# A change to a kernel

A Trainium2 kernel in raw Bass. Each change is traced through the code before it is run; then its result is given, and at the end why.

## The inputs

From the reference program:

~~~python
kernel_name = 'mk_gnn_preln_d2_gnn_r8_15b216'
~~~

The reference program's inputs, by name, type and shape:

~~~text
x: float32 [12500, 128]
src: int32 [400000]
dst: int32 [400000]
edge_attr_64: float32 [400000, 64]
edge_type_8: int32 [400000]
edge_weight1: float32 [400000, 1]
L0_gnn_We1: float32 [320, 32]
L0_gnn_be1: float32 [32]
L0_gnn_We2: float32 [32, 128]
L0_gnn_be2: float32 [128]
L0_gnn_Wn1: float32 [256, 64]
L0_gnn_bn1: float32 [64]
L0_gnn_Wn2: float32 [64, 128]
L0_gnn_bn2: float32 [128]
L1_gnn_W: float32 [8, 128, 128]
L1_gnn_b: float32 [8, 128]
~~~

## The kernel

This version passes the check below. Parts that the changes do not touch are left out, as marked.

~~~python
import concourse.bass as bass
from concourse import mybir
from contextlib import ExitStack
def gnn_two_layers(nc, x, src_t, dst_t, etype_t, weight_t, dst_c, edge_cols,
                   we1, be1, we2, be2, wn1, bn1, wn2, bn2, w_rel, b_rel, out):
    f32, bf16, i32, u32 = mybir.dt.float32, mybir.dt.bfloat16, mybir.dt.int32, mybir.dt.uint32
    ALU, ACT, AX = mybir.AluOpType, mybir.ActivationFunctionType, mybir.AxisListType
    ds = bass.ds
    P = 128
    NPAD, D = x.shape
    TPG = 7
    NG = NPAD // (P * TPG)
    NTILE = NG * TPG
    TC = 4
    CH = TC * P
    NCH = src_t.shape[1] // TC
    NROW = dst_c.shape[0]
    NPAIR = NCH // 2
    SL = 4
    W = 32
    EA = edge_cols.shape[1] // 2
    H1 = we2.shape[0]
    H2 = wn2.shape[0]
    QR = H1 + H2
    R = w_rel.shape[0]
    MAXPASS = (NPAD + W - 1) // W
# ... lines 27 to 32 stand in the diff
    p_tab = nc.dram_tensor("p_tab", [NPAD, H1], f32).ap()
    qr_tab = nc.dram_tensor("qr_tab", [3, NPAD, QR], bf16).ap()
    h_tab = nc.dram_tensor("h_tab", [NPAD, D], f32).ap()
    base_d = nc.dram_tensor("base_d", [QP, QC], f32).ap()
    range_d = nc.dram_tensor("range_d", [QP, QC], f32).ap()
    ctx = ExitStack()
    with ctx:
        def sb(name, shape, dt=f32):
            return ctx.enter_context(nc.sbuf_tensor(name, shape, dt))
        def sem(name):
            return ctx.enter_context(nc.semaphore(name))
        def slot_sems(name, n=SL):
            return [sem(f"{name}{k}") for k in range(n)]
        w_node = sb("w_node", [P, P])
        bias_node = sb("bias_node", [P, P])
        w1_pair = sb("w1_pair", [P, 2, P])
        w2_tile = sb("w2_tile", [P, TC, P])
        wn1_msg = sb("wn1_msg", [P, H2])
        wn2_half = sb("wn2_half", [P, 2, P])
# ... lines 52 to 55 left out
        ident = sb("ident", [P, P])
        fold_tiles = sb("fold_tiles", [P, W])
        iota_i = sb("iota_i", [P, W], i32)
        iota_f = sb("iota_f", [P, W])
        iota_key_i = sb("iota_key_i", [P, R, W], i32)
        iota_key = sb("iota_key", [P, R, W])
        row_i = sb("row_i", [3 * W, 1], i32)
# ... lines 63 to 75 left out
        res = sb("res", [P, NTILE, D])
# ... lines 77 to 85 left out
        pass_i = in_agg(MAXPASS, 1).bitcast(i32)
        pass_f = in_agg(MAXPASS, 1)
        x_in = sb("x_in", [P, 2, TPG, D])
        hT = sb("hT", [P, TPG * P])
        stats = sb("stats", [P, 2, TPG, 6])
        mv = sb("mv", [P, 2, TPG, 2])
# ... lines 92 to 104 left out
        def table_rows(first, n, dt=f32):
# ... lines 106 to 108 left out
        pqr = table_rows(0, P)
        qr_res = table_rows(P, QR)
        qr_hi, qr_mid, qr_lo = (table_rows(P + QR + k * QR // 2, QR, bf16) for k in range(3))
        ea = [in_shared("edges", TC * EA) for s in range(SL)]
        prow = [in_shared("edges", TC * H1).rearrange("p (t o) -> p t o", o=H1) for s in range(SL)]
        msg1_sb, msg2_sb = (in_shared("edges", CH) for _ in range(2))
        rows_place = sb("rows_place", [P, SL * TC * D])
        dst_wide = [rows_place[0:3 * W, s * CH:(s + 1) * CH].bitcast(i32) for s in range(SL)]
        rows = [rows_place[:, s * TC * D:(s + 1) * TC * D].rearrange("p (t d) -> p t d", d=D) for s in range(SL)]
        RW = R * W
        hot_rel = [shared[:, k * TC * RW:(k + 1) * TC * RW].rearrange("p (t n) -> p t n", n=RW) for k in range(2)]
        rel_sums = [x_in[:, k, :, :].rearrange("p j d -> p (j d)")[:, 0:2 * RW].rearrange("p (r c n) -> p r c n", r=R, c=2)
                    for k in range(2)]
        et_w = [sb(f"et_w{s}", [P, TC, R]) for s in range(SL)]
        w_sums = [sb(f"w_sums{k}", [R, 2, W]) for k in range(2)]
        offset = [sb(f"offset{k}", [P, 2 * TC]) for k in range(2)]
        key = [sb(f"key{k}", [P, 2 * TC]) for k in range(2)]
        idx = [sb(f"idx{s}", [P, TC], i32) for s in range(SL)]
        qr_w = [sb(f"qr_w{s}", [3 * W, QR], bf16) for s in range(SL)]
        hot = [sb(f"hot{s}", [P, TC, W]) for s in range(SL)]
        hotT = [sb(f"hotT{s}", [3 * W, CH], bf16) for s in range(2)]
# ... lines 130 to 135 stand in the diff
        node_consts_landed = sem("node_consts_landed")
        dst_landed = sem("dst_landed")
        dstf_landed = sem("dstf_landed")
        zeroed = sem("zeroed")
        ident_set = sem("ident_set")
        ramps_set = sem("ramps_set")
        fold_step = sem("fold_step")
        range_set = sem("range_set")
        range_stored = sem("range_stored")
        range_back = sem("range_back")
        prep_step, edges_set = sem("prep_step"), sem("edges_set")
        ids_landed, weight_landed = sem("ids_landed"), sem("weight_landed")
        passes_set = sem("passes_set")
        x_in_moved = slot_sems("x_in_moved", 2)
        stats_done, aggr_done, eps_added = sem("stats_done"), sem("aggr_done"), sem("eps_added")
        std_done, rstd_done, centred = sem("std_done"), sem("rstd_done"), sem("centred")
        h_done, res_done = sem("h_done"), slot_sems("res_done", 2)
        h_transposed, hT_copied = slot_sems("h_transposed", 2), sem("hT_copied")
        pqr_ready, pqr_biased = sem("pqr_ready"), sem("pqr_biased")
        hi_done, res1_done, mid_done = sem("hi_done"), sem("res1_done"), sem("mid_done")
        lo_done = sem("lo_done")
        p_stored, parts_stored = slot_sems("p_stored", 2), slot_sems("parts_stored", 2)
        agg_staged, agg_transposed = slot_sems("agg_staged", 2), slot_sems("agg_transposed", 2)
        mid_added, mid_centred = slot_sems("mid_added", 2), slot_sems("mid_centred", 2)
        mid_h_done = slot_sems("mid_h_done", 2)
        agg_cleared = sem("agg_cleared")
        out_stored = sem("out_stored")
        fin_even, fin_relu, fin_odd = sem("fin_even"), sem("fin_relu"), sem("fin_odd")
        pass_ready = sem("pass_ready")
        pass_step = sem("pass_step")
        idx_landed, ea_landed = slot_sems("idx_landed"), slot_sems("ea_landed")
        qr_landed, prow_landed = slot_sems("qr_landed"), slot_sems("prow_landed")
        dst_wide_landed = slot_sems("dst_wide_landed")
        h1_summed, h2_summed, hot_built = slot_sems("h1_summed"), slot_sems("h2_summed"), slot_sems("hot_built")
        msg1_summed, msg2_summed = sem("msg1_summed"), sem("msg2_summed")
        tiles_summed, chunk_summed = sem("tiles_summed"), sem("chunk_summed")
        h1_done, msg1_done, h2_done = sem("h1_done"), sem("msg1_done"), sem("h2_done")
        msg2_biased, msg2_done = sem("msg2_biased"), sem("msg2_done")
        tiles_copied, agg_added = sem("tiles_copied"), sem("agg_added")
        idx1_landed, rows_landed = slot_sems("idx1_landed"), slot_sems("rows_landed")
        offsets_set, keys_set, hot1_built = sem("offsets_set"), sem("keys_set"), slot_sems("hot1_built")
# ... lines 177 to 182 stand in the diff
            (w_node[:, H1:2 * H1], we1[D:2 * D, :]),
            (w_node[:, 2 * H1:P], wn1[0:D, :]),
        ]
        bias_node_parts = [
            (bias_node[:, H1:2 * H1], be1.partition_broadcast(P)),
            (bias_node[:, 2 * H1:P], bn1.partition_broadcast(P)),
        ]
        N_NODE_CONST = len(w_node_parts) + len(bias_node_parts)
        edge_consts = [
            (wn1_msg[:, :], wn1[D:2 * D, :]),
            (be2_col[:, :], be2.rearrange("(p o) -> p o", o=1)),
            (w_rel_sb[:, :, :], w_rel.rearrange("r f o -> f r o")),
            (b_rel_sb[:, :], b_rel),
        ] + [(bn2_rep[:, t * D:(t + 1) * D], bn2.partition_broadcast(P)) for t in range(TC)] + [
            (w1_pair[b * EA:(b + 1) * EA, q, (2 * q + b) * H1:(2 * q + b + 1) * H1], we1[2 * D:2 * D + EA, :])
            for q in range(2) for b in range(2)
        ] + [(w2_tile[j * H1:(j + 1) * H1, j, :], we2) for j in range(TC)] \
          + [(wn2_half[a * H2:(a + 1) * H2, a, :], wn2) for a in range(2)]
        N_CONST = len(edge_consts)
        MOVES = 16 * (NG // 2)
        HALVES = ((0, 4), (4, TPG))
        SLOT_USES = [(NCH - s + SL - 1) // SL for s in range(SL)]
        HALF_USES = [(NPAIR + 1) // 2, NPAIR // 2]
        class Chunk:
            def __init__(self, m, quad, u):
                self.m, self.slot, q = m, u % SL, quad + u // SL
                self.i = q * SL + self.slot
                self.turn = m * SLOT_USES[self.slot] + q
                self.n = m * NCH + self.i
        class Pair:
            def __init__(self, m, quad, u):
                quad, self.half = quad + u // 2, u % 2
                self.chunks = [Chunk(m, quad, 2 * self.half + k) for k in range(2)]
                self.turn = m * HALF_USES[self.half] + quad
                self.other_turn = m * HALF_USES[1 - self.half] + quad + self.half
                self.n = m * NPAIR + 2 * quad + self.half
                self.m, self.quad = m, quad
                self.tiles = ds((quad * SL + 2 * self.half) * TC, 2 * TC)
        def paired(m_, eng, step):
            L = (NPAIR - 2) // 2
            at = lambda i, quad=0: Pair(m_, quad + i // 2, i % 2)
            step(at(0), None, at(1))
            with eng.Fori(0, L) as quad:
                for i in range(1, 3):
                    step(at(i, quad), at(i - 1, quad), at(i + 1, quad))
# ... lines 228 to 233 stand in the diff
                self.i = it * 2 + b
                self.n = self.i + phase * NG
                self.turn = it + phase * (NG // 2)
        def lagged(eng, step, phase=0):
            L = (NG - 4) // 2
            at = lambda i, it=0: Group(it + i // 2, i % 2, phase)
            for i in range(3):
                step(at(i), at(i - 1) if i else None, at(i + 1))
            with eng.Fori(0, L) as it:
                for i in range(3, 5):
                    step(at(i, it), at(i - 1, it), at(i + 1, it))
            for i in range(2 * L + 3, NG):
                step(at(i), at(i - 1), at(i + 1) if i + 1 < NG else None)
            step(None, at(NG - 1), None)
        def all_groups(eng, step, phase=0):
            for b in range(2):
                step(Group(0, b, phase))
            with eng.Fori(1, NG // 2) as it:
                for b in range(2):
                    step(Group(it, b, phase))
        def wait_if(eng, semaphore, count):
            if not (isinstance(count, int) and count == 0):
                eng.wait_ge(semaphore, count)
        def all_chunks(eng, m, step):
            with eng.Fori(0, NCH // SL) as quad:
                for u in range(SL):
                    step(Chunk(m, quad, u))
            for u in range(NCH % SL):
                step(Chunk(m, NCH // SL, u))
        def pipelined(m_, eng, step):
            L = (NCH - 3) // SL
            at = lambda i, quad=0: Chunk(m_, quad + i // SL, i % SL)
# ... lines 266 to 273 left out
            step(None, None, at(NCH - 1), None)
        def all_free(eng, *semaphores):
            for semaphore in semaphores:
                eng.nop(nofuse=True).then_inc(semaphore, 1)
        def hold(eng):
            eng.nop(nofuse=True)
        def number_of_passes(eng):
            eng.wait_ge(passes_set, 1)
            return eng.value_load(passes_i[0:1, 0:1], min_val=1, max_val=MAXPASS)
        def window_start(eng, c):
            return eng.value_load(base_i[0:1, ds(c.i, 1)], min_val=0, max_val=TOP)
        def node_rows(t, group):
            return t[ds(group * (TPG * P), TPG * P), :].rearrange("(j p) d -> p j d", p=P)
        def wide(ap, n):
            p, a = ap.shape
            return ap.rearrange("p (a b) -> p a b", b=1).broadcast_to([p, a, n])
# ... lines 290 to 359 stand in the diff
                sp.dma_start(x_in[:, k.b, :, :], node_rows(x, k.i)).then_inc(x_in_moved[k.b], 16)
            load_x(Group(0, 0))
            load_x(Group(0, 1))
            for there, source in w_node_parts:
                sp.dma_start(there, source).then_inc(node_consts_landed, 16)
            sp.wait_ge(zeroed, 1)
            for there, source in bias_node_parts:
                sp.dma_start(there, source).then_inc(node_consts_landed, 16)
            sp.dma_start(dst_rows[:, :, :], dst_c.rearrange("(q k) e -> q k e", q=QP)).then_inc(dst_landed, 16)
            def store_tables(k):
                b = k.b
                sp.wait_ge(pqr_biased, 2 * k.n + 2)
                hold(sp)
                sp.dma_start(node_rows(p_tab, k.i), pqr[b][:, :, 0:H1]).then_inc(p_stored[b], 16)
                sp.wait_ge(lo_done, k.n + 1)
                hold(sp)
                for t, part in enumerate((qr_hi, qr_mid, qr_lo)):
                    sp.dma_start(node_rows(qr_tab[t], k.i), part[b][:, :, :]).then_inc(parts_stored[b], 16)
            def step(k, before):
                sp.wait_ge(res_done[k.b], k.turn + 1)
                hold(sp)
                load_x(Group(k.it + 1, k.b))
                if before:
                    store_tables(before)
            last = NG // 2 - 1
            step(Group(0, 0), None)
            sp.dma_start(dst_f[:, :].bitcast(i32), dst_t).then_inc(dstf_landed, 16)
            step(Group(0, 1), Group(0, 0))
            sp.wait_ge(zeroed, 4)
            for there, source in edge_consts[:N_CONST // 2]:
                sp.dma_start(there, source).then_inc(consts_landed, 16)
            step(Group(1, 0), Group(0, 1))
            for there, source in edge_consts[N_CONST // 2:]:
                sp.dma_start(there, source).then_inc(consts_landed, 16)
# ... lines 394 to 402 left out
            with sp.Fori(1, last - 1) as it:
                piece = ds(it * cols - cols, cols)
                step(Group(it, 1), Group(it, 0))
                sp.dma_start(et_key[:, piece].bitcast(i32), etype_t[:, piece]).then_inc(ids_landed, 16)
# ... lines 407 to 411 left out
            sp.wait_ge(parts_stored[0], 48 * (NG // 2))
            passes = number_of_passes(sp)
            def layer0_pass(m):
                sp.wait_ge(pass_ready, m + 1)
                hold(sp)
                def step(c):
                    s = c.slot
                    sp.wait_ge(h1_summed[s], c.turn + 1)
                    hold(sp)
                    sp.dma_start(idx[s][:, :], src_t[:, ds(c.i * TC, TC)]).then_inc(idx_landed[s], 16)
                    sp.dma_start(ea[s][:, :], edge_cols[ds(c.i, 1), :, :].rearrange("c p n -> (c p) n")).then_inc(ea_landed[s], 16)
                    sp.wait_ge(hot_built[s], c.turn + 1)
                    hold(sp)
                    sp.dma_start(dst_wide[s], dst_c[ds(c.i, 1), :].rearrange("c e -> (c e)").partition_broadcast(3 * W))\
                      .then_inc(dst_wide_landed[s], 16)
                    sp.wait_ge(parts_stored[1], 48 * (NG // 2))
                    start = window_start(sp, c)
                    sp.wait_ge(h2_summed[s], c.turn + 1)
                    hold(sp)
                    sp.dma_start(qr_w[s][:, :], qr_tab[:, ds(start, W), :]).then_inc(qr_landed[s], 16)
                all_chunks(sp, m, step)
            with sp.Fori(0, passes) as m:
                layer0_pass(m)
            with sp.Fori(0, NG // 2) as it:
                for b in range(2):
                    sp.wait_ge(mid_h_done[b], it + 1)
                    hold(sp)
                    sp.dma_start(node_rows(h_tab, it * 2 + b), x_in[:, b, :, :]).then_inc(x_in_moved[b], 16)
            for b in range(2):
# ... lines 441 to 452 stand in the diff
                for b in range(2):
                    g = it * 2 + b
                    if b == 0:
                        sp.wait_ge(fin_even, 2 * it + 2)
                    else:
                        sp.wait_ge(fin_odd, it + 2)
# ... lines 459 to 464 stand in the diff
            def std_of(k):
                act.wait_ge(eps_added, k.n + 1)
                act.activation(std[:, k.b, :], var_eps[:, k.b, :], ACT.Sqrt).then_inc(std_done, 1)
            def step(group, before, after):
                if group:
                    b = group.b
                    act.wait_ge(h_transposed[b], 2 * group.turn + 1)
                    act.activation(hT[:, 0:4 * P], bank[0][:, 0:4 * P], ACT.Copy).then_inc(hT_copied, 1)
                    act.wait_ge(h_transposed[b], 2 * group.turn + 2)
                    act.activation(hT[:, 4 * P:TPG * P], bank[1][:, 0:(TPG - 4) * P], ACT.Copy).then_inc(hT_copied, 1)
                if before:
                    b = before.b
                    act.wait_ge(pqr_biased, 2 * before.n + 2)
                    act.activation(qr_hi[b], pqr[b][:, :, H1:P], ACT.Copy).then_inc(hi_done, 1)
                if after:
                    std_of(after)
                if before:
                    act.wait_ge(res1_done, before.n + 1)
                    act.activation(qr_mid[b], qr_res[b], ACT.Copy).then_inc(mid_done, 1)
# ... lines 484 to 486 left out
            act.activation(dst_f[:, :], dst_f[:, :].bitcast(i32), ACT.Copy).then_inc(edges_set, 1)
            def relu_h2(c):
                act.wait_ge(h2_summed[c.slot], c.turn + 2)
                act.activation(h2_sb[:, :], ps_h2[:, 0:2 * P], ACT.Relu).then_inc(h2_done, 1)
            def copy_tile_sums(c):
                act.wait_ge(tiles_summed, c.n + 1)
                act.activation(tile_sums[:, :], ps_tiles[:, 0:D], ACT.Copy).then_inc(tiles_copied, 1)
# ... lines 494 to 500 left out
            passes = number_of_passes(act)
            def step(c, before, before2, after):
                if before:
                    relu_h2(before)
                if before2:
                    copy_tile_sums(before2)
                if c:
                    relu_msg1(c)
                if before:
                    relu_msg2(before)
            with act.Fori(0, passes) as m:
                pipelined(m, act, step)
            def stage_agg(it, g, b):
                wait_if(act, agg_transposed[b], 2 * it)
                act.activation(agg_group[b][:, :], agg[:, ds(g * (TPG * P), TPG * P)], ACT.Copy).then_inc(agg_staged[b], 1)
            act.wait_ge(agg_added, passes * NCH + 1)
            stage_agg(0, 0, 0)
            def step(group, before, after):
                if after:
                    stage_agg(after.it, after.i, after.b)
                if group:
                    std_of(group)
                if before:
                    b = before.b
                    act.wait_ge(rstd_done, before.n + 1)
                    act.wait_ge(mid_centred[b], before.it + 1)
                    for j in range(TPG):
                        ins = act.activation(x_in[:, b, j, :], x_in[:, b, j, :], ACT.Relu, scale=rstd[:, b, j:j + 1])
                    ins.then_inc(mid_h_done[b], 1)
            lagged(act, step, phase=1)
            act.wait_ge(ids_landed, 16 * (NG // 2 - 3))
            act.activation(et_key[:, :], et_key[:, :].bitcast(i32), ACT.Copy, scale=float(KEY), bias=1.0).then_inc(edges_set, 1)
            def copy_sums(p):
                for k, c in enumerate(p.chunks):
                    if k == 0:
                        act.wait_ge(projected[p.half], p.turn + 1)
                    act.wait_ge(scattered[c.slot], c.turn + 2)
                    act.activation(rel_sums[p.half][:, :, k, :],
                                   bank[c.slot][:, 0:RW].rearrange("p (r n) -> p r n", n=W), ACT.Copy)
                    act.activation(w_sums[p.half][:, k, :], bank[c.slot][0:R, RW:RW + W], ACT.Copy)\
                       .then_inc(sums_copied[c.slot], 1)
# ... lines 542 to 547 left out
            for b in range(2):
                act.wait_ge(pair_added[b], passes * HALF_USES[b] + 1)
            def relu_odd(it):
                act.wait_ge(fin_odd, it + 1)
                for a, (t0, t1) in enumerate(HALVES):
                    act.wait_ge(agg_transposed[1], 2 * (it + NG // 2) + a + 1)
                    act.activation(x_in[:, 1, t0:t1, :], bank[2 + a][:, 0:(t1 - t0) * P].rearrange("p (j d) -> p j d", d=D),
                                   ACT.Relu).then_inc(fin_relu, 1)
# ... lines 556 to 563 left out
        def _(dve):
            all_free(dve, *hot_built, *pair_added)
            def statistics(k, there):
# ... lines 567 to 574 left out
                ins.then_inc(aggr_done, 1)
                dve.wait_ge(aggr_done, k.n + 1)
                dve.tensor_scalar_add(var_eps[:, b, :], mv[:, b, :, 1], EPS).then_inc(eps_added, 1)
# ... lines 578 to 580 left out
            def first_norm(k):
                b = k.b
                dve.wait_ge(x_in_moved[b], 16 * k.turn + 16)
                hold(dve)
                statistics(k, lambda j: x_in[:, b, j, :])
                wait_if(dve, h_transposed[b], 2 * k.turn)
                wait_if(dve, res_done[b], k.turn)
                dve.tensor_tensor(h[b], x_in[:, b, :, :], wide(mv[:, b, :, 0], D), ALU.subtract).then_inc(centred, 1)
# ... lines 589 to 618 left out
            def step(group, before, after):
                if group:
                    first_norm(group)
                if before:
                    add_bias(before)
                if group and isinstance(group.i, int) and group.i == 0:
                    ramps()
                    dve.wait_ge(node_consts_landed, 16 * N_NODE_CONST)
                if group and isinstance(group.i, int) and group.i == 1:
                    least_and_range()
# ... lines 629 to 658 left out
            passes = number_of_passes(dve)
# ... lines 660 to 677 left out
            def step(c, before, before2, after):
                if c:
                    relu_h1(c)
                if after:
                    build_hot(after)
                if before2:
                    add_chunk(before2)
                if before:
                    bias_msg2(before)
# ... lines 687 to 692 left out
            def step(group, before, after):
                if group:
                    b = group.b
                    for a, (t0, t1) in enumerate(HALVES):
                        there = res[:, ds(group.i * TPG + t0, t1 - t0), :]
                        dve.wait_ge(agg_transposed[b], 2 * group.it + a + 1)
                        dve.tensor_tensor(there, there, bank[2 * b + a][:, 0:(t1 - t0) * P].rearrange("p (j d) -> p j d", d=D),
                                          ALU.add).then_inc(mid_added[b], 1)
                    dve.wait_ge(mid_added[b], 2 * group.it + 2)
                    hold(dve)
                    wait_if(dve, mid_centred[b], group.it)
                    hold(dve)
                    statistics(group, lambda j: res[:, ds(group.i * TPG + j, 1), :].rearrange("p j d -> p (j d)"))
                if before:
                    wait_if(dve, mid_h_done[before.b], before.it)
                    hold(dve)
                    reciprocals(before)
# ... lines 710 to 718 left out
            def build_hot1(p):
# ... lines 720 to 723 left out
                for n, c in enumerate(p.chunks):
                    dve.wait_ge(scattered[c.slot], c.turn + 1)
                    match_window(c)
                    for t in range(TC):
                        at = ds(c.i * TC + t, 1)
# ... lines 729 to 734 left out
                for n, c in enumerate(p.chunks):
                    u = c.slot
                    if p.half:
                        dve.wait_ge(scattered[u - 2], p.m * SLOT_USES[u - 2] + p.quad + 2)
                    else:
                        dve.wait_ge(scattered[u + 2], p.m * SLOT_USES[u + 2] + p.quad + 1)
                        dve.wait_ge(scattered[u], c.turn + 1)
# ... lines 742 to 746 left out
            def add_pair(p):
                for n, c in enumerate(p.chunks):
                    start = window_start(dve, c)
                    dve.wait_ge(projected[p.half], p.turn + 2)
                    if n == 0:
                        dve.wait_ge(pair_added[p.half], p.turn + 1)
                        dve.wait_ge(pair_added[1 - p.half], p.other_turn + 1)
                    else:
                        dve.wait_ge(half_added, p.n + 1)
                    dve.tensor_tensor(agg[:, ds(start, W)], agg[:, ds(start, W)], bank[4 + p.half][:, n * W:(n + 1) * W],
                                      ALU.add).then_inc(pair_added[p.half] if n else half_added, 1)
            def step1(pair, before, after):
                if after:
                    build_hot1(after)
                if before:
                    add_pair(before)
# ... lines 763 to 768 left out
            with dve.Fori(0, NG // 2) as it:
                for a, (t0, t1) in enumerate(HALVES):
                    dve.wait_ge(agg_transposed[0], 2 * (it + NG // 2) + a + 1)
                    there = res[:, ds(it * 2 * TPG + t0, t1 - t0), :]
# ... lines 773 to 777 left out
        def _(pe):
            all_free(pe, *h1_summed, *h2_summed, *scattered, *projected)
            pe.wait_ge(ident_set, 2)
# ... lines 781 to 790 left out
            def step(k):
                pe.wait_ge(h_done, k.n + 1)
                wait_if(pe, hT_copied, 2 * k.n)
                for a, (t0, t1) in enumerate(HALVES):
                    for j in range(t0, t1):
                        ins = pe.transpose(bank[a][:, (j - t0) * P:(j - t0 + 1) * P], h[k.b][:, j, :], ident[:, :])
                    ins.then_inc(h_transposed[k.b], 1)
                wait_if(pe, pqr_biased, 2 * k.n)
                for a, (t0, t1) in enumerate(HALVES):
                    pe.wait_ge(hT_copied, 2 * k.n + a + 1)
                    for j in range(t0, t1):
                        ins = pe.matmul(bank[2 + a][:, (j - t0) * P:(j - t0 + 1) * P],
                                        hT[:, j * P:(j + 1) * P], w_node[:, :], start=True, stop=True)
                    ins.then_inc(pqr_ready, 1)
# ... lines 805 to 807 left out
            def sum_h1(c):
                s = c.slot
                pe.wait_ge(ea_landed[s], 16 * c.turn + 16)
                for q in range(2):
                    pe.matmul(ps_h1[:, 0:P], w1_pair[:, q, :], ea[s][:, q * P:(q + 1) * P], start=(q == 0), stop=False)
                pe.wait_ge(qr_landed[s], 16 * c.turn + 16)
                pe.wait_ge(hot_built[s], c.turn + 2)
# ... lines 815 to 817 left out
                pe.wait_ge(prow_landed[s], 16 * TC * c.turn + 16 * TC)
                pe.matmul(ps_h1[:, 0:P], prow[s][:, :, :].rearrange("p t o -> p (t o)"), ident[:, :], start=False, stop=True)\
                  .then_inc(h1_summed[s], 1)
# ... lines 821 to 825 left out
            def sum_h2(c):
                s = c.slot
                pe.wait_ge(msg1_done, c.n + 1)
                for a in range(2):
                    there = ps_h2[a * H2:(a + 1) * H2, 0:2 * P]
# ... lines 831 to 847 left out
            def sum_chunk(c):
                pe.wait_ge(tiles_copied, c.n + 1)
                pe.wait_ge(agg_added, c.n + 1)
                pe.matmul(ps_agg[:, 0:W], tile_sums[:, :], fold_tiles[:, :], start=True, stop=True).then_inc(chunk_summed, 1)
            passes = number_of_passes(pe)
            def step(c, before, before2, after):
                if before:
                    sum_h2(before)
                if c:
                    sum_h1(c)
                if before2:
                    sum_tiles(before2)
                if c:
                    sum_msg1(c)
                if before2:
                    sum_chunk(before2)
                if before:
                    sum_msg2(before)
# ... lines 866 to 878 stand in the diff
                ins.then_inc(scattered[s], 1)
            def project(p):
                for c in p.chunks:
                    pe.wait_ge(sums_copied[c.slot], c.turn + 2)
                pe.wait_ge(pair_added[p.half], p.turn + 1)
                there = bank[4 + p.half][:, 0:2 * W]
                for r in range(R):
                    pe.matmul(there, w_rel_sb[:, r, :], rel_sums[p.half][:, r, :, :].rearrange("p c n -> p (c n)"),
# ... lines 887 to 900 stand in the diff
           L0_gnn_Wn1, L0_gnn_bn1, L0_gnn_Wn2, L0_gnn_bn2, L1_gnn_W, L1_gnn_b):
    import numpy as np
    import concourse.bacc as bacc
    from concourse import mybir
    from concourse.bass_utils import run_bass_kernel_spmd
    nodes, width = x.shape
    edges = src.shape[0]
    group, chunk, tiles, block = 2 * 7 * 128, 512, 4, 2 * 512
    n_pad = -(-nodes // group) * group - nodes
    e_pad = -(-edges // block) * block - edges
    n_chunks = (edges + e_pad) // chunk
    def padded(a, n, value=0):
        a = np.asarray(a)
        return np.concatenate([a, np.full((n,) + a.shape[1:], value, a.dtype)])
    def by_partition(a):
        return np.ascontiguousarray(a.reshape(n_chunks, chunk // tiles, tiles).transpose(1, 0, 2).reshape(chunk // tiles, -1))
# ... lines 917 to 941 left out
~~~

## The check

Each version is built for the chip and then run in the instruction-level simulator with its race detector on. The run must end, and the outputs must be finite and agree with the reference within bounds. A version can fail by a data race, a semaphore race, a deadlock, NaN or inf, wrong values, a read of memory that it has not written, or a refusal by the build. The simulator fills memory that was never written with NaN and refuses most reads of bytes that still belong to an earlier tile. The race detector takes semaphore waits and drains, with what follows from them, as order. Queue order serves between TensorE's matmuls and transposes, except in the row-tile case below; on another engine it does not order a compute instruction's write after an earlier compute instruction's read, whatever the distance. It also counts as data races, when nothing orders them, two engines on one PSUM bank and 32-partition quadrant, reads included; two matmuls from different row tiles of one tiling mode into one bank and quadrant; and two Pool instructions in which different Q7 cores both read or both write the same 16 partitions, the cores being counted from each operand's start partition. A wait on an engine's compute instruction covers its earlier compute instructions. Most reads of SBUF or PSUM bytes last written under another tensor's name are refused, padding included.

## Change 1, to the kernel above

~~~diff
--- before.py
+++ after.py
@@ -27,6 +27,9 @@
     TOP = NPAD - W
     KEY = W + 2
     EPS = 1e-5
+    SUP = 16
+    NSUP = NCH // SUP
+    SINGLE_AT = 13
     assert NG % 2 == 0 and NCH % 2 == 0 and NCH > 2 * SL and TC * H1 == P and 2 * H2 == P and 2 * EA == P and 3 * W <= P
     QP = max(q for q in range(1, P + 1) if NROW % q == 0)
     QC = NROW // QP
@@ -130,6 +133,8 @@
         h1_sb = sb("h1_sb", [P, P])
         h2_sb = sb("h2_sb", [P, 2 * P])
         tile_sums = sb("tile_sums", [P, D])
+        single_rows = h[0][:, 0:2, :]
+        row_ids = h[0][0:1, 2:4, :].bitcast(i32)
         bank = [ctx.enter_context(nc.psum_tensor(f"bank{k}", [P, 512], f32)) for k in range(8)]
         ps_h1, ps_msg1, ps_h2, ps_msg2, ps_tiles, ps_agg = bank[0:6]
         consts_landed = sem("consts_landed")
@@ -177,6 +182,7 @@
         scattered, sums_copied = slot_sems("scattered"), slot_sems("sums_copied")
         projected, half_added, pair_added = slot_sems("projected", 2), sem("half_added"), slot_sems("pair_added", 2)
         pass1_ready, pass1_step = sem("pass1_ready"), sem("pass1_step")
+        row_ids_landed, single_landed = sem("row_ids_landed"), sem("single_landed")
         block = ctx.enter_context(nc.Block())
         w_node_parts = [
             (w_node[:, 0:H1], we1[0:D, :]),
@@ -228,6 +234,25 @@
             for i in range(2 * L + 1, NPAIR):
                 step(at(i), at(i - 1), at(i + 1) if i + 1 < NPAIR else None)
             step(None, at(NPAIR - 1), None)
+        SINGLE_ROWS = [12 if u % 2 == 0 and u < 12 else 8 for u in range(SINGLE_AT)]
+        assert sum(SINGLE_ROWS) == P and NSUP % 2 == 0 and NSUP * SUP + SINGLE_AT < NCH
+        class Single:
+            def __init__(self, m, k, half):
+                self.n, self.half = m * NSUP + k, half
+                self.ids_turn = m * (NSUP + 1) + k
+                self.k = k
+        def superchunks(eng, m, step):
+            with eng.Fori(0, NSUP // 2) as two:
+                for half in range(2):
+                    for u in range(SUP):
+                        step(Chunk(m, two * (2 * SUP // SL) + (half * SUP + u) // SL, u % SL), u, Single(m, two * 2 + half, half))
+            for u in range(NSUP * SUP, NCH):
+                step(Chunk(m, 0, u), None, None)
+        def rows_counted(c, single, passed):
+            tiles = TC * (c.turn + 1)
+            if c.slot == SINGLE_AT % SL:
+                tiles = tiles - (single.n if single else c.m * NSUP + NSUP) - passed
+            return 16 * tiles
         class Group:
             def __init__(self, it, b, phase=0):
                 self.it, self.b = it, b
@@ -290,70 +315,6 @@
         def tiled(ap, n):
             p, a = ap.shape
             return ap.rearrange("p (b a) -> p b a", b=1).broadcast_to([p, n, a])
-        @block.gpsimd
-        def _(pool):
-            all_free(pool, fin_odd)
-            pool.memset(bias_node[:, 0:H1], 0.0).then_inc(zeroed, 1)
-            pool.memset(w1_pair[:, :, :], 0.0).then_inc(zeroed, 1)
-            pool.memset(w2_tile[:, :, :], 0.0).then_inc(zeroed, 1)
-            pool.memset(wn2_half[:, :, :], 0.0).then_inc(zeroed, 1)
-            pool.iota(iota_i[:, :], [[1, W]], base=0, channel_multiplier=0).then_inc(ramps_set, 1)
-            pool.iota(iota_key_i[:, :, :], [[KEY, R], [1, W]], base=1, channel_multiplier=0).then_inc(ramps_set, 1)
-            for k in range(3):
-                pool.wait_ge(ramps_set, k + 2)
-                pool.iota(row_i[k * W:(k + 1) * W, :], [[0, 1]], base=0, channel_multiplier=1).then_inc(ramps_set, 1)
-            pool.wait_ge(ramps_set, 5)
-            pool.memset(ident[:, :], 0.0).then_inc(ident_set, 1)
-            pool.wait_ge(ident_set, 1)
-            pool.affine_select(out=ident[:, :], in_=ident[:, :], compare_op=ALU.not_equal, fill=1.0, base=0,
-                               pattern=[[-1, P]], channel_multiplier=1).then_inc(ident_set, 1)
-            pool.iota(pass_i[:, :], [[W, MAXPASS]], base=0, channel_multiplier=0).then_inc(ramps_set, 1)
-            def gather(c, table, rows_of, used, idx_there, landed):
-                s = c.slot
-                pool.wait_ge(used[s], c.turn + 1)
-                hold(pool)
-                pool.wait_ge(idx_there[s], 16 * c.turn + 16)
-                hold(pool)
-                for t in range(TC):
-                    pool.indirect_dma_start(
-                        out=rows_of[s][:, t, :], out_offset=None, in_=table,
-                        in_offset=bass.IndirectOffsetOnAxis(ap=idx[s][:, t:t + 1], axis=0),
-                    ).then_inc(landed[s], 16)
-            def step(group, before, after):
-                if group:
-                    b = group.b
-                    pool.wait_ge(x_in_moved[b], 16 * group.turn + 16)
-                    pool.wait_ge(h_done, group.n + 1)
-                    pool.tensor_tensor(res[:, ds(group.i * TPG, TPG), :], h[b], x_in[:, b, :, :], ALU.add).then_inc(res_done[b], 1)
-                if before:
-                    b = before.b
-                    pool.wait_ge(hi_done, before.n + 1)
-                    pool.tensor_tensor(qr_res[b], pqr[b][:, :, H1:P], qr_hi[b], ALU.subtract).then_inc(res1_done, 1)
-                    pool.wait_ge(mid_done, before.n + 1)
-                    pool.tensor_tensor(qr_lo[b], qr_res[b], qr_mid[b], ALU.subtract).then_inc(lo_done, 1)
-            lagged(pool, step)
-            for b in range(2):
-                pool.wait_ge(p_stored[b], 16 * (NG // 2))
-            pool.wait_ge(parts_stored[0], 48 * (NG // 2))
-            passes = number_of_passes(pool)
-            with pool.Fori(0, passes) as m:
-                all_chunks(pool, m, lambda c: gather(c, p_tab, prow, h1_summed, idx_landed, prow_landed))
-            def centre(k):
-                pool.wait_ge(aggr_done, k.n + 1)
-                hold(pool)
-                pool.wait_ge(x_in_moved[k.b], MOVES + 16 * k.it)
-                pool.tensor_tensor(x_in[:, k.b, :, :], res[:, ds(k.i * TPG, TPG), :], wide(mv[:, k.b, :, 0], D), ALU.subtract)\
-                    .then_inc(mid_centred[k.b], 1)
-            all_groups(pool, centre, phase=1)
-            for b in range(2):
-                pool.wait_ge(x_in_moved[b], 2 * MOVES)
-            passes = number_of_passes(pool)
-            with pool.Fori(0, passes) as m:
-                all_chunks(pool, m, lambda c: gather(c, h_tab, rows, scattered, idx1_landed, rows_landed))
-            with pool.Fori(0, NG // 2) as it:
-                pool.wait_ge(fin_relu, 2 * it + 2)
-                there = res[:, ds((it * 2 + 1) * TPG, TPG), :]
-                pool.tensor_tensor(there, there, x_in[:, 1, :, :], ALU.add).then_inc(fin_odd, 1)
         @block.sync
         def _(sp):
             def load_x(k):
@@ -441,12 +402,29 @@
                 sp.wait_ge(x_in_moved[b], 2 * MOVES)
             passes = number_of_passes(sp)
             def layer1_pass(m):
-                def step(c):
+                def load_ids(k, half):
+                    sp.dma_start(row_ids[0:1, half, :], src_t[:, ds((k * SUP + SINGLE_AT) * TC, 1)].rearrange("p o -> o p"),
+                                 allow_slow_non_contiguous=True)\
+                      .then_inc(row_ids_landed, 16)
+                def step(c, u, single):
                     s = c.slot
                     sp.wait_ge(scattered[s], c.turn + 1)
                     hold(sp)
                     sp.dma_start(idx[s][:, :], src_t[:, ds(c.i * TC, TC)]).then_inc(idx1_landed[s], 16)
-                all_chunks(sp, m, step)
+                    if single is None:
+                        return
+                    if u == 0:
+                        sp.wait_ge(row_ids_landed, 16 * single.ids_turn + 16)
+                        hold(sp)
+                        load_ids(single.k + 1, 1 - single.half)
+                    if u < SINGLE_AT:
+                        first, n = sum(SINGLE_ROWS[:u]), SINGLE_ROWS[u]
+                        _, at = nc.values_load_multi_w_load_instructions(
+                            row_ids[0:1, single.half, first:first + n], engines=(sp.engine,), min_val=0, max_val=NPAD - 1)
+                        for p, row in zip(range(first, first + n), at):
+                            sp.dma_start(single_rows[p:p + 1, single.half, :], h_tab[ds(row, 1), :]).then_inc(single_landed, 16)
+                load_ids(0, 0)
+                superchunks(sp, m, step)
             with sp.Fori(0, passes) as m:
                 layer1_pass(m)
             with sp.Fori(0, NG // 2) as it:
@@ -459,6 +437,73 @@
                     hold(sp)
                     sp.dma_start(node_rows(out, g), res[:, ds(g * TPG, TPG), :]).then_inc(out_stored, 16)
             sp.wait_ge(out_stored, 16 * NG)
+        @block.gpsimd
+        def _(pool):
+            all_free(pool, fin_odd)
+            pool.memset(bias_node[:, 0:H1], 0.0).then_inc(zeroed, 1)
+            pool.memset(w1_pair[:, :, :], 0.0).then_inc(zeroed, 1)
+            pool.memset(w2_tile[:, :, :], 0.0).then_inc(zeroed, 1)
+            pool.memset(wn2_half[:, :, :], 0.0).then_inc(zeroed, 1)
+            pool.iota(iota_i[:, :], [[1, W]], base=0, channel_multiplier=0).then_inc(ramps_set, 1)
+            pool.iota(iota_key_i[:, :, :], [[KEY, R], [1, W]], base=1, channel_multiplier=0).then_inc(ramps_set, 1)
+            for k in range(3):
+                pool.wait_ge(ramps_set, k + 2)
+                pool.iota(row_i[k * W:(k + 1) * W, :], [[0, 1]], base=0, channel_multiplier=1).then_inc(ramps_set, 1)
+            pool.wait_ge(ramps_set, 5)
+            pool.memset(ident[:, :], 0.0).then_inc(ident_set, 1)
+            pool.wait_ge(ident_set, 1)
+            pool.affine_select(out=ident[:, :], in_=ident[:, :], compare_op=ALU.not_equal, fill=1.0, base=0,
+                               pattern=[[-1, P]], channel_multiplier=1).then_inc(ident_set, 1)
+            pool.iota(pass_i[:, :], [[W, MAXPASS]], base=0, channel_multiplier=0).then_inc(ramps_set, 1)
+            def gather(c, table, rows_of, used, idx_there, landed, tiles=range(TC)):
+                s = c.slot
+                pool.wait_ge(used[s], c.turn + 1)
+                hold(pool)
+                pool.wait_ge(idx_there[s], 16 * c.turn + 16)
+                hold(pool)
+                for t in tiles:
+                    pool.indirect_dma_start(
+                        out=rows_of[s][:, t, :], out_offset=None, in_=table,
+                        in_offset=bass.IndirectOffsetOnAxis(ap=idx[s][:, t:t + 1], axis=0),
+                    ).then_inc(landed[s], 16)
+            def step(group, before, after):
+                if group:
+                    b = group.b
+                    pool.wait_ge(x_in_moved[b], 16 * group.turn + 16)
+                    pool.wait_ge(h_done, group.n + 1)
+                    pool.tensor_tensor(res[:, ds(group.i * TPG, TPG), :], h[b], x_in[:, b, :, :], ALU.add).then_inc(res_done[b], 1)
+                if before:
+                    b = before.b
+                    pool.wait_ge(hi_done, before.n + 1)
+                    pool.tensor_tensor(qr_res[b], pqr[b][:, :, H1:P], qr_hi[b], ALU.subtract).then_inc(res1_done, 1)
+                    pool.wait_ge(mid_done, before.n + 1)
+                    pool.tensor_tensor(qr_lo[b], qr_res[b], qr_mid[b], ALU.subtract).then_inc(lo_done, 1)
+            lagged(pool, step)
+            for b in range(2):
+                pool.wait_ge(p_stored[b], 16 * (NG // 2))
+            pool.wait_ge(parts_stored[0], 48 * (NG // 2))
+            passes = number_of_passes(pool)
+            with pool.Fori(0, passes) as m:
+                all_chunks(pool, m, lambda c: gather(c, p_tab, prow, h1_summed, idx_landed, prow_landed))
+            def centre(k):
+                pool.wait_ge(aggr_done, k.n + 1)
+                hold(pool)
+                pool.wait_ge(x_in_moved[k.b], MOVES + 16 * k.it)
+                pool.tensor_tensor(x_in[:, k.b, :, :], res[:, ds(k.i * TPG, TPG), :], wide(mv[:, k.b, :, 0], D), ALU.subtract)\
+                    .then_inc(mid_centred[k.b], 1)
+            all_groups(pool, centre, phase=1)
+            for b in range(2):
+                pool.wait_ge(x_in_moved[b], 2 * MOVES)
+            passes = number_of_passes(pool)
+            def step1(c, u, single):
+                gather(c, h_tab, rows, scattered, idx1_landed, rows_landed,
+                       range(1, TC) if single and u == SINGLE_AT else range(TC))
+            with pool.Fori(0, passes) as m:
+                superchunks(pool, m, step1)
+            with pool.Fori(0, NG // 2) as it:
+                pool.wait_ge(fin_relu, 2 * it + 2)
+                there = res[:, ds((it * 2 + 1) * TPG, TPG), :]
+                pool.tensor_tensor(there, there, x_in[:, 1, :, :], ALU.add).then_inc(fin_odd, 1)
         @block.scalar
         def _(act):
             all_free(act, *sums_copied)
@@ -866,13 +911,17 @@
             with pe.Fori(0, passes) as m:
                 pipelined(m, pe, step)
             all_groups(pe, lambda k: transpose_agg(k, k.it, mid_added))
-            def scatter(c):
+            def scatter(c, u, single):
                 s = c.slot
                 pe.wait_ge(hot1_built[s], c.turn + 1)
-                pe.wait_ge(rows_landed[s], 16 * TC * c.turn + 16 * TC)
+                alone = single and u == SINGLE_AT
+                pe.wait_ge(rows_landed[s], rows_counted(c, single, 1 if single and u >= SINGLE_AT else 0))
+                if alone:
+                    pe.wait_ge(single_landed, 16 * P * single.n + 16 * P)
                 pe.wait_ge(sums_copied[s], c.turn + 1)
                 for t in range(TC):
-                    pe.matmul(bank[s][:, 0:RW], rows[s][:, t, :], hot_rel[s % 2][:, t, :], start=(t == 0), stop=(t == TC - 1))
+                    there = single_rows[:, single.half, :] if alone and t == 0 else rows[s][:, t, :]
+                    pe.matmul(bank[s][:, 0:RW], there, hot_rel[s % 2][:, t, :], start=(t == 0), stop=(t == TC - 1))
                 for t in range(TC):
                     ins = pe.matmul(bank[s][0:R, RW:RW + W], et_w[s][:, t, :], hot[s][:, t, :],
                                     start=(t == 0), stop=(t == TC - 1))
@@ -887,14 +936,23 @@
                               start=(r == 0), stop=False)
                 pe.matmul(there, b_rel_sb[:, :], w_sums[p.half][:, :, :].rearrange("p c n -> p (c n)"), start=False, stop=True)\
                   .then_inc(projected[p.half], 1)
-            def step1(pair, before, after):
+            def step1(pair, before, u, single):
                 if pair:
-                    for c in pair.chunks:
-                        scatter(c)
+                    for k, c in enumerate(pair.chunks):
+                        scatter(c, u + k if single else None, single)
                 if before:
                     project(before)
+            PAIRS = SUP // 2
             with pe.Fori(0, passes) as m:
-                paired(m, pe, step1)
+                at = lambda i, two=0: Pair(m, two * PAIRS + i // 2, i % 2)
+                step1(at(0), None, 0, Single(m, 0, 0))
+                with pe.Fori(0, NSUP // 2) as two:
+                    for i in range(1, 2 * PAIRS + 1):
+                        ahead, half, u = i // (2 * PAIRS), i // PAIRS % 2, i % PAIRS * 2
+                        step1(at(i, two), at(i - 1, two), u, Single(m, (two + ahead) * 2 + half, half))
+                for i in range(NSUP * PAIRS + 1, NPAIR):
+                    step1(at(i), at(i - 1), None, None)
+                step1(None, at(NPAIR - 1), None, None)
             all_groups(pe, lambda k: transpose_agg(k, k.it + NG // 2, (fin_even, fin_relu)))
     return nc
 def kernel(x, src, dst, edge_attr_64, edge_type_8, edge_weight1, L0_gnn_We1, L0_gnn_be1, L0_gnn_We2, L0_gnn_be2,
~~~

### Trace

1. The diff in order.
- Constants: `SUP = 16`, `NSUP = NCH // SUP`, `SINGLE_AT = 13`.
- Views of `h[0]`: `single_rows` (slabs 0 and 1) and `row_ids` (partition 0, slabs 2 and 3, as i32).
- Semaphores: `row_ids_landed`, `single_landed`.
- Helpers: `SINGLE_ROWS`, `Single`, `superchunks`, `rows_counted`.
- The Pool block moves below the SP block. `gather` takes `tiles`, and layer 1 skips tile 0 at u = 13.
- SP layer 1: `load_ids`, register loads of row numbers, and one row DMA per node row into `single_rows`.
- PE: `scatter` takes u and single, uses new counts and reads `single_rows`. The `paired` loop on PE is replaced by a superchunk loop.

2. Shapes. `rows[s][:, t, :]` is the stationary operand for a bank with P partitions, so D = 128 and `h[0][:, 0:2, :]` is [128, 2, 128]. `single_rows[:, half, :]` is then [128, 128] f32, a legal stand-in for a `rows` tile. `row_ids` is [1, 2, 128] and each load brings 128 ids. `SINGLE_ROWS` has 12 at u = 0, 2, 4, 6, 8, 10 (72) and 8 at the other seven (56), total 128, which matches its assertion.

3. Moved Pool block: does any text change besides `tiles` and `step1`? The memsets, iotas, `lagged`, `centre` and the final adds are the same lines. Each engine keeps its own stream, so the block's place in the source alters no wait.

4. Is the PE chunk order right? `PAIRS` is 8. Prologue: pair 0, u = 0, single 0. In the loop, i = 1 gives u = 2; i = 7 gives u = 14, half 0; i = 8 gives half 1, u = 0, chunks 16 and 17; i = 16 gives ahead = 1, half 0, u = 0, chunks 32 and 33, single (two+1)*2. On the last trip that is single k = NSUP with the first tail chunks. The tail then runs from pair NSUP*8+1. Every pair appears once, each followed by `project` of the one before, as in the old order.

5. Do the `rows_landed` counts match? Slot 1 holds u = 1, 5, 9, 13. In pass 0, chunk 13 has turn 3: 4*4 − 0 − 1 = 15 tiles. Pool issued 4+4+4+3 = 15. Chunk 17 has turn 4, single.n = 1, passed 0: 20 − 1 = 19, and Pool issued 15+4. For tail chunk NSUP*16+1 on the loop's last trip, single.n = m*NSUP+NSUP with passed 0. A later tail chunk takes `c.m * NSUP + NSUP`, the same number. The counts agree.

6. Can a `single_rows` half be overwritten while PE reads it? Half 0 is read at chunk 13 and next written for k = 2 from chunk 32. SP first waits `scattered[0]` for chunk 32: turn 8, value 9, being the one free increment and eight scatters, the last of them chunk 28. PE scattered chunk 13 before that, and the wait covers it. The overwrite is ordered.

7. Is `h_tab` complete when SP reads its rows? `sp.wait_ge(x_in_moved[b], 2 * MOVES)` stands before the pass loop for the second half, and the Pool gathers use the same gate. The tables are in place.

8. `row_ids` inside a pass: at k = 0, u = 0, SP waits `16 * ids_turn + 16` = 16, then loads k = 1 into half 1. At k = 1 it waits 32, then loads k = 2 into half 0. Each load is issued only after all earlier ones have landed, so the wait has only one set of increments. The register values of half 0 were consumed by DMAs that SP issued earlier. The last load, k = NSUP, stays inside `src_t` by the assertion on NCH.

9. `row_ids` at a pass boundary: NSUP is even, so k = NSUP−1 has half 1 and loads k = NSUP into half 0. Nothing waits for that DMA in the tail. The next pass begins with `load_ids(0, 0)`, also into half 0. The Trainium skill's DMA page says two DMAs through the same engine or queue are not ordered and that the completion semaphore is the only order. With passes ≥ 2 these two writes of half 0 have no wait on `row_ids_landed` between them. The pass count depends on data that is not printed, so this point is only conditional.

10. `single_landed` is one semaphore for both halves. PE at chunk 13 waits `16 * P * single.n + 16 * P`, 2048 for n = 0. May SP issue rows for single 1 before that wait is met? Single 1 begins at chunk 16, slot 0, turn 4. SP first waits `scattered[0]` ≥ 5: the free increment plus chunks 0, 4, 8, 12. Chunk 12 is scattered by PE immediately before chunk 13. So chunk 12's `scattered` increment releases SP while PE is still at the wait in chunk 13.

11. Does something else make SP wait for single 0's rows? Between u = 12 and chunk 16, SP waits `scattered[1]` for chunk 9, `scattered[2]` for chunk 10, `scattered[3]` for chunk 11 and `scattered[0]` for chunk 12. None of those PE instructions waited on `single_landed`. `row_ids_landed` ≥ 32 covers ids only. The `idx1_landed` waits belong to Pool and cover idx loads. SP therefore issues 12 row DMAs at chunk 16, u = 0, worth 192 increments, while the 128 DMAs of single 0 may be unfinished.

12. Consequence in numbers: if none of the increments of the last 8 rows of single 0, issued at u = 12, is counted, the count is 1920. Eight of the twelve new DMAs bring it to 2048. PE passes. The DMA page describes this same failure for two in-flight groups that share a semaphore, and asks for one semaphore per in-flight slot. Completion is not FIFO even for one issuing engine, so issue order on SP does not order these increments for the wait. Does chunk 17 widen the gap? It waits for chunk 13's scatter, so only u = 0's rows can intrude. Those twelve suffice.

13. Deadlock: at chunk 13 PE needs rows issued at u ≤ 12. SP at u = 12 waits for chunk 8's scatter, and Pool needs only `idx1_landed` and `scattered`. No cycle appears.

14. The definition of `h` lies in lines left out, so aliasing of slabs 0 to 3 with memory live in layer 1 cannot be tested.

15. Weighing. The wait on `single_landed` can be met by increments of the next superchunk, already in pass 0 at chunk 13, with no ordering edge to prevent it. The detector follows semaphore order, so the forecast is a semaphore race there. The `row_ids` overwrite at a pass boundary comes later and needs a second pass.

Verdict before the run: it fails with a semaphore race (chance of passing: 8 in 100).

### Result

The version failed with a semaphore race.

~~~text
SemaphoreRace: SP (I-2730) increments semaphore 230:single_landed from 2048 to 2064 and is not ordered after PE (I-9176)'s wait for it >= 2048, which can be met by SP (I-720) (incremented it to 16), SP (I-725) (incremented it to 32), SP (I-730) (incremented it to 48), SP (I-735) (incremented it to 64), SP (I-740) (incremented it to 80), SP (I-745) (incremented it to 96), SP (I-750) (incremented it to 112), SP (I-755) (incremented it to 128), SP (I-760) (incremented it to 144), SP (I-765) (incremented it to 160), SP (I-770) (incremented it to 176), SP (I-775) (incremented it to 192), SP (I-862) (incremented it to 208), SP (I-867) (incremented it to 224), SP (I-872) (incremented it to 240), SP (I-877) (incremented it to 256), SP (I-882) (incremented it to 272), SP (I-887) (incremented it to 288), SP (I-892) (incremented it to 304), SP (I-897) (incremented it to 320), SP (I-1026) (increment
~~~

## Trying a fix

Steps 10 to 12 found it: SP (I-2730), raising `single_landed` from 2048 to 2064, is single 1's first row DMA, unordered after PE (I-9176)'s wait for 2048 at chunk 13. The setter list is cut. Each half gets its own semaphore, and step 9's pass boundary gets a wait.

~~~diff
--- before.py
+++ after.py
@@ -183,5 +183,5 @@
         projected, half_added, pair_added = slot_sems("projected", 2), sem("half_added"), slot_sems("pair_added", 2)
         pass1_ready, pass1_step = sem("pass1_ready"), sem("pass1_step")
-        row_ids_landed, single_landed = sem("row_ids_landed"), sem("single_landed")
+        row_ids_landed, single_landed = sem("row_ids_landed"), slot_sems("single_landed", 2)
         block = ctx.enter_context(nc.Block())
         w_node_parts = [
@@ -423,7 +423,10 @@
                             row_ids[0:1, single.half, first:first + n], engines=(sp.engine,), min_val=0, max_val=NPAD - 1)
                         for p, row in zip(range(first, first + n), at):
-                            sp.dma_start(single_rows[p:p + 1, single.half, :], h_tab[ds(row, 1), :]).then_inc(single_landed, 16)
+                            sp.dma_start(single_rows[p:p + 1, single.half, :], h_tab[ds(row, 1), :])\
+                              .then_inc(single_landed[single.half], 16)
                 load_ids(0, 0)
                 superchunks(sp, m, step)
+                sp.wait_ge(row_ids_landed, 16 * Single(m, NSUP, 0).ids_turn + 16)
+                hold(sp)
             with sp.Fori(0, passes) as m:
                 layer1_pass(m)
@@ -918,5 +921,5 @@
                 pe.wait_ge(rows_landed[s], rows_counted(c, single, 1 if single and u >= SINGLE_AT else 0))
                 if alone:
-                    pe.wait_ge(single_landed, 16 * P * single.n + 16 * P)
+                    pe.wait_ge(single_landed[single.half], 8 * P * (single.n - single.half) + 16 * P)
                 pe.wait_ge(sums_copied[s], c.turn + 1)
                 for t in range(TC):
~~~

Half 0 is next raised from chunk 32, after SP's wait covers chunk 28 and thus PE's wait at chunk 13. `NSUP` is even, so n = 0, 1, 2 give 2048, 2048, 4096 on alternating semaphores. The end wait asks for exactly the `NSUP + 1` id loads of each pass. One more semaphore is needed. The left-out layout of `h` and the reuse of `row_ids` after SP's register loads remain the main risks. Chance of passing: 82 in 100.

The patched version ran through, but was refused by a rule of the check.

~~~text
negative_wait: it waits on a semaphore against a negative constant, or a register that may be negative, for which a chip waits for ever: leave such a wait out: ['PE_tmp_8891', 'PE_tmp_8988', 'PE_tmp_9082', 'PE_tmp_9178', 'PE_tmp_9281', 'PE_tmp_9375', 'PE_tmp_9469', 'PE_tmp_9565', 'PE_tmp_9672', 'PE_tmp_9766', 'PE_tmp_9850', 'PE_tmp_9934']
loaded_wait: it waits on a semaphore against a value that is loaded from memory and that nothing bounds; a chip waits for ever on a negative one: load it with value_load(min_val=, max_val=), which asserts them, or wait against max(value, 0): ['PE_tmp_8891', 'PE_tmp_8988', 'PE_tmp_9082', 'PE_tmp_9178', 'PE_tmp_9281', 'PE_tmp_9375', 'PE_tmp_9469', 'PE_tmp_9565', 'PE_tmp_9672', 'PE_tmp_9766', 'PE_tmp_9850', 'PE_tmp_9934']
~~~

### A second try, on top of the first

The first fault is gone: the patched version ran through, and a rule on waits that it hid now shows. All twelve names are PE registers. They fit the `rows_landed` wait on slot 1, where `rows_counted` subtracts `single.n`, or `c.m * NSUP + NSUP`, from `TC * (c.turn + 1)`: chunk 1 before the loop, chunks 5 to 33 in steps of 4 in it, likely three in the tail. True counts are positive (4, 8, 12, 15, 19), but a subtracted loop register leaves no bound that the rule accepts. That subtraction came with change 1. A repair can take the same counts from added terms. Within single k, `c.turn` is `m * SLOT_USES[s] + 4 * k + u // 4`, so a pass weighs `TC * SLOT_USES[s] - NSUP` and a single 15. The half-semaphore wait subtracts only a constant and fits none of the names.

~~~diff
--- before.py
+++ after.py
@@ -249,9 +249,12 @@
             for u in range(NSUP * SUP, NCH):
                 step(Chunk(m, 0, u), None, None)
-        def rows_counted(c, single, passed):
-            tiles = TC * (c.turn + 1)
-            if c.slot == SINGLE_AT % SL:
-                tiles = tiles - (single.n if single else c.m * NSUP + NSUP) - passed
-            return 16 * tiles
+        def rows_counted(c, single, u):
+            if c.slot != SINGLE_AT % SL:
+                return 16 * TC * (c.turn + 1)
+            before = c.m * (16 * (TC * SLOT_USES[c.slot] - NSUP))
+            if single:
+                passed = 1 if u >= SINGLE_AT else 0
+                return before + single.k * (16 * (TC * SUP // SL - 1)) + 16 * (TC * (u // SL + 1) - passed)
+            return before + 16 * (TC * (c.i // SL + 1) - NSUP)
         class Group:
             def __init__(self, it, b, phase=0):
@@ -919,5 +922,5 @@
                 pe.wait_ge(hot1_built[s], c.turn + 1)
                 alone = single and u == SINGLE_AT
-                pe.wait_ge(rows_landed[s], rows_counted(c, single, 1 if single and u >= SINGLE_AT else 0))
+                pe.wait_ge(rows_landed[s], rows_counted(c, single, u))
                 if alone:
                     pe.wait_ge(single_landed[single.half], 8 * P * (single.n - single.half) + 16 * P)
~~~

The new form gives 4, 8, 12, 15 tiles for chunks 1, 5, 9, 13 and 19 for chunk 17; with k = `NSUP` and u = 1 it gives 15 * `NSUP` + 4, as before. No loop value is subtracted now, and every constant is positive. The tail uses whole Python numbers. The remaining risk is that the rule also objects to another register expression; the values were already accepted in the run. Chance of passing: 88 in 100.

The patched version passed the check.

The run confirms the new arithmetic for `rows_landed` and, with the first try, the semaphore per half; the patched version was not run on a chip. The race is cured. The rewrite of `rows_counted` leaves every awaited count as it was and only meets the rule on registers. In the tail the chunk term is a whole Python number, but `before` still holds the pass register `c.m`. The wait and `hold(sp)` after `superchunks` answer step 9 and give up the last id load's overlap with the next pass; no run tested them alone.

## Why change 1 failed

The deciding rule is that an increment which a wait does not count is safe when it is ordered after that wait, or after the increments that the wait counted. The Trainium skill's DMA page adds that DMAs in flight which share a semaphore can fill each other's count, seen on trn2 as stale data. This kernel was not run on a chip.

Before the change, all four tiles of chunk 13 came from `gather` and were counted on its slot's own `rows_landed`. Pool refilled that slot only behind `scattered` of the same slot, hence after PE's wait. `single_landed` had no such gate.

The second refusal has its own rule: a register that a semaphore wait is held against has to be shown non-negative, since a chip waits for ever on a negative one. The true counts were positive, so this was a missing bound and not a wrong count. Sums of non-negative loop values with positive factors supply the bound.

The trace in hindsight. Steps 10 to 12 decided it, and their counts match the message.

Step 9's point, the load of k = `NSUP` into half 0 and then `load_ids(0, 0)` with no wait on `row_ids_landed` between them, is met in the patched version by the wait at the end of the pass. No run reported that overwrite, and the printed text does not show whether a second pass occurred, so whether it does harm is untested.

Step 5 rightly found the `rows_landed` counts equal, but a correct value was not enough: the form with a subtracted loop value was refused once the race was gone.

Step 14 rested on left-out lines. The pass of the patched version, with the same `single_rows` and `row_ids` views, gives no sign of an aliasing fault in the simulator.

To carry over. When row DMAs are double-buffered by halves, find the earliest point at which the issuer may start the next half and check whether the reader has already passed its wait on the current one, or the increments that this wait counts have all been waited for. If neither is sure, a single running count is unsafe: give each half its own semaphore, or add a wait that makes one of the two sure. Build the awaited counts so that their bound shows, for instance from added, non-negative terms, or wait against `max(value, 0)` as the message offers.
